# A change to a kernel

A Trainium2 kernel in raw Bass. Each change is traced through the code before it is run; then its result is given, and at the end why.

## The inputs

From the reference program:

~~~python
kernel_name = 'mk_adj_resnorm_d2_adj_r2_402dfb'
_drawn_inputs = setup_inputs
def setup_inputs(seed: int=0):
    np.random.seed(seed)
    _w = jnp.asarray
    def _rec_inputs():
        import jax
        import jax.numpy as jnp
        _gk = jax.random.key(seed)
        x = -0.0005207 + 1.001 * jax.random.normal(jax.random.fold_in(_gk, 1), (8192, 128), jnp.float32)
        _a = jax.random.bernoulli(jax.random.fold_in(_gk, 2), 0.000976562, (8192, 8192))
        _a = jnp.logical_or(_a, jnp.swapaxes(_a, -1, -2))
        _a = jnp.logical_or(_a, jnp.eye(8192, dtype=bool))
        _af = _a.astype(jnp.float32)
        _af = _af * jax.random.uniform(jax.random.fold_in(_gk, 3), (8192, 8192), jnp.float32, 0.05, 1)
        adj = _af
        return (x, adj)
    x, adj = _rec_inputs()
    def _L0_gnn_setup():
        import jax, jax.numpy as jnp
        import numpy as np
        N = 8192
        F_IN = 128
        F_OUT = 128
        key = jax.random.key(seed)
        k1, k2, k3, k4 = jax.random.split(key, 4)
        x = jax.random.normal(k1, (N, F_IN), dtype=jnp.float32)
        adj = jax.random.uniform(k2, (N, N), dtype=jnp.float32)
        bound = 1.0 / np.sqrt(2 * F_IN)
        W = jax.random.uniform(k3, (F_OUT, 2 * F_IN), minval=-bound, maxval=bound, dtype=jnp.float32)
        b = jax.random.uniform(k4, (F_OUT,), minval=-bound, maxval=bound, dtype=jnp.float32)
        return {'x': x, 'adj': adj, 'W': W, 'b': b}
    _L0_gnn_all = _L0_gnn_setup()
    _L0_gnn_in = {k: v for k, v in _L0_gnn_all.items() if k in ('W', 'b')}
    del _L0_gnn_all
    def _L1_gnn_setup():
        import jax, jax.numpy as jnp
        import numpy as np
        N = 4096
        IN_DIM = 128
        OUT_DIM = 128
        EDGE_P = 0.002
        key = jax.random.key(seed)
        k1, k2, k3, k4 = jax.random.split(key, 4)
        H = jax.random.normal(k1, (N, IN_DIM), dtype=jnp.float32)
        A = (jax.random.uniform(k2, (N, N)) < EDGE_P).astype(jnp.float32)
        limit = np.sqrt(6.0 / (IN_DIM + OUT_DIM)).astype(np.float32)
        W = jax.random.uniform(k3, (OUT_DIM, IN_DIM), minval=-limit, maxval=limit, dtype=jnp.float32)
        bound = 1.0 / np.sqrt(IN_DIM)
        b = jax.random.uniform(k4, (OUT_DIM,), minval=-bound, maxval=bound, dtype=jnp.float32)
        return {'H': H, 'A': A, 'W': W, 'b': b}
    _L1_gnn_all = _L1_gnn_setup()
    _L1_gnn_in = {k: v for k, v in _L1_gnn_all.items() if k in ('W', 'b')}
    del _L1_gnn_all
    return {'x': x, 'adj': adj, 'L0_gnn_W': _L0_gnn_in['W'], 'L0_gnn_b': _L0_gnn_in['b'], 'L1_gnn_W': _L1_gnn_in['W'], 'L1_gnn_b': _L1_gnn_in['b']}
def setup_inputs(seed=0):
    import zlib
    import numpy as np
    out = dict(_drawn_inputs(seed))
    spreads = {}
    factors = {}
    for name, (base, spread) in spreads.items():
        noise = np.random.default_rng([zlib.crc32(name.encode()), seed]).standard_normal(out[name].shape)
        drawn = base * np.exp(spread * noise) if base else spread * noise
        out[name] = jnp.asarray(drawn.astype(out[name].dtype))
    for name, factor in factors.items():
        out[name] = (out[name] * factor).astype(out[name].dtype)
    return out
~~~

## The kernel

This version passes the check below. Parts that the changes do not touch are left out, as marked.

~~~python
import concourse.bass as bass
from concourse import mybir
from contextlib import ExitStack
P = 128
F = 128
MB = 512
KC = MB // P
NB = 16
SB = 4
TILE = KC * MB
RAW = 4
STAGED = 4
LAST = F - 1
EPS = 1e-5
TINY = 1.2e-38
def row_steps(row):
    s, r = divmod(row, SB)
    fresh = [("F", row, j) for j in range(SB * s, NB)]
    double = [("D", row, j) for j in range(SB * s)]
    late = [("L", SB * u + r, SB * (s - 1) + v) for u in range(s) for v in range(SB)]
    mixed = fresh[:8]
    for n, step in enumerate(double):
        mixed += [step, late[n]] + fresh[8 + n:9 + n]
    return mixed + fresh[8 + len(double):]
def last_steps():
    c = NB - SB
    head = [(0, c), (0, c + 1), (0, c + 2), (1, c), (1, c + 1), (1, c + 2), (0, c + 3), (2, c), (1, c + 3),
            (2, c + 1), (2, c + 2), (2, c + 3)]
    return [("X", *at) for at in head + [(i, j) for i in range(3, NB) for j in range(c, NB)]]
STEPS = [step for row in range(NB) for step in row_steps(row)] + last_steps()
COUNT = len(STEPS)
END0 = [max(t for t, (kind, i, _) in enumerate(STEPS) if i == row and kind in "FD") for row in range(NB)]
OWN = {row: max(t for t, (kind, i, _) in enumerate(STEPS) if i == row and kind == "D") for row in range(SB, NB)}
END1 = [max(t for t, (kind, i, _) in enumerate(STEPS) if i == row and kind == "X") for row in range(NB)]
LATE = [t for t, (kind, _, _) in enumerate(STEPS) if kind == "L"]
GROUPS = [LATE[n:n + SB] for n in range(0, len(LATE), SB)]
DIAGONAL = [t for t, (kind, i, j) in enumerate(STEPS) if kind in "LX" and i == j]
def two_layers(nc, tiles, x_t, w0_t, w1_t, b0, b1, eye, out):
    fp32, fp32r = mybir.dt.float32, mybir.dt.float32r
    ALU, ACT = mybir.AluOpType, mybir.ActivationFunctionType
    x1_spill = nc.dram_tensor("x1_spill", (NB, P, MB), fp32, kind="Internal").ap()
    low_spill = nc.dram_tensor("low_spill", (NB, P, MB), fp32, kind="Internal").ap()
    out_v = out.rearrange("(i c p) f -> i p c f", c=KC, p=P)
    def loads(t):
        return t // RAW + (t % RAW > 0)
    def ended0(t):
        return [row for row in range(NB) if END0[row] == t]
    def owned(t):
        return [row for row in OWN if OWN[row] == t]
    def ended1(t):
        return [row for row in range(NB) if END1[row] == t]
    def grouped(t):
        return [n for n in range(len(GROUPS)) if GROUPS[n][-1] == t]
    ctx = ExitStack()
    with ctx:
        def sb(name, shape, dt=fp32):
            return ctx.enter_context(nc.sbuf_tensor(name, shape, dt))
        def pb(name):
            return ctx.enter_context(nc.psum_tensor(name, [P, MB], fp32))
        def sem(name):
            return ctx.enter_context(nc.semaphore(name))
        def chunked(t):
            return t.rearrange("p (c f) -> p c f", c=KC)
        z_hi = sb("z_hi", [P, NB, KC, F], fp32r)
        z_lo = sb("z_lo", [P, NB, KC, F], fp32r)
        g_hi = sb("g_hi", [P, NB, KC, F], fp32r)
# ... lines 67 to 70 left out
        acc_t = sb("acc_t", [P, MB])
# ... lines 72 to 78 left out
        w1c = sb("w1c", [P, F])
# ... lines 80 to 85 left out
        minus_half = sb("minus_half", [P, 2 * KC])
        stats = sb("stats", [P, KC, 6])
# ... lines 88 to 92 left out
        dinv = sb("dinv", [P, NB * KC])
        mean_var2 = sb("mean_var2", [P, 3, KC, 2])
        pow_in2 = sb("pow_in2", [P, KC])
        rstd2 = sb("rstd2", [P, 3, KC])
# ... lines 97 to 100 left out
        x1_back = z_hi[:, :, :, :].bitcast(fp32)
        low_back = z_lo[:, :, :, :].bitcast(fp32).rearrange("p j c f -> p j (c f)")
        sum_t = [acc_t, wide]
        relu_v = chunked(low_late)
        h2 = [chunked(t[:, :]) for t in (h, x1, low_own)]
        acc0, acc1, own, ps_tr, late0, late1 = (pb(n) for n in ("acc0", "acc1", "own", "ps_tr", "late0", "late1"))
        acc = [acc0, acc1]
        late = [late0, late1]
        ps_z = [chunked(t[:, :]) for t in (late0, late1, ps_tr, own)]
        last_sum = [acc0, own, acc1]
        ps_out = [chunked(t[:, :]) for t in late]
        tr_v = chunked(ps_tr[:, :])
        s_warm = sem("acc_t_zeroed")
        s_chunk = [sem(f"first_tile_chunk{c}_loaded") for c in range(KC)]
        s_hi0 = sem("first_tile_chunks_a_hi_ready")
        s_wnld, s_wn = sem("wn_loaded"), sem("wn_shifted")
        s_const, s_fill = sem("const_loaded"), sem("constants_filled")
        s_w, s_w1fill, s_w1ld, s_mean, s_w1 = (sem(n) for n in ("ws_ready", "w1_room_filled", "w1_loaded",
                                                                "w1_mean_in_psum", "w1_centred"))
# ... lines 120 to 124 left out
        s_hifree, s_lofree = sem("a_hi_multiplied"), sem("a_lo_multiplied")
        s_xt, s_row, s_oa = sem("x_t_loaded"), sem("layer0_row_done"), sem("acc_t_ready")
        s_tr, s_h, s_stat = sem("h_in_psum"), sem("h_ready"), sem("stats_ready")
        s_rstd, s_gr, s_gh, s_g = sem("powers_ready"), sem("g_raw_ready"), sem("g_hi_ready"), sem("g_ready")
        s_x1, s_x1st = sem("x1_ready"), sem("x1_stored")
        s_own, s_ownst = sem("own_low_copied"), sem("own_low_stored")
        s_sum, s_latest = sem("late_low_copied"), sem("late_low_stored")
        s_back, s_x1last = sem("x1_and_low_back"), sem("last_x1_moved")
        s_acc, s_pj, s_relu = sem("row_sum_ready"), sem("row_projected"), sem("relu_ready")
        s_res, s_stat2, s_rstd2 = sem("residual_added"), sem("last_stats_ready"), sem("last_powers_ready")
        s_y = sem("y_ready")
        s_yst = [sem(f"y_stored{n}") for n in range(3)]
        s_ylast = sem("last_y_stored")
        s_dve, s_pool = sem("dve_step"), sem("pool_step")
        block = ctx.enter_context(nc.Block())
        @block.sync
        def _(sp):
            def load_x(j):
                if j >= STAGED:
                    sp.wait_ge(s_zp, j - STAGED + 1)
                sp.dma_start(staged[j % STAGED], x_t[:, j * MB:(j + 1) * MB]).then_inc(s_xs[j % STAGED], 16)
            sp.dma_start(wn_t[:, :], w0_t[F:2 * F, :]).then_inc(s_wnld, 16)
            load_x(0)
            for t, (_, row, col) in enumerate(STEPS):
                if 0 < t < NB:
                    load_x(t)
                if t >= RAW:
                    sp.wait_ge(s_lo, t - RAW + 1)
                n = t % RAW
                if t == 0:
                    for c in range(KC):
                        sp.dma_start(raw[:, c * MB:(c + 1) * MB], tiles[0, :, c * MB:(c + 1) * MB]
                                     ).then_inc(s_chunk[c], 16)
                else:
                    sp.dma_start(raw[:, n * TILE:(n + 1) * TILE], tiles[row * NB + col, :, :]).then_inc(s_raw[n], 16)
            sp.wait_ge(s_y, NB)
            n = (NB - 1) % 3
            sp.dma_start(out_v[NB - 1, :, :, :], h2[n]).then_inc(s_ylast, 16)
            for n in range(3):
                sp.wait_ge(s_yst[n], 16 * len(range(n, NB - 1, 3)))
            sp.wait_ge(s_ylast, 16)
        @block.scalar
        def _(act):
            def round_z(j):
                act.wait_ge(s_zp, j + 1)
                nc.scalar.activation(z_hi[:, j, :, 0:LAST], ps_z[j % len(ps_z)][:, :, 0:LAST], ACT.Copy
                                     ).then_inc(s_zh, 1)
            def round_tile(t):
                n = t % RAW
                act.wait_ge(s_raw[n], 16 * loads(t))
                if t in DIAGONAL:
                    act.wait_ge(s_diag, DIAGONAL.index(t) + 1)
                if t >= 2:
                    act.wait_ge(s_hifree, t - 1)
                    act.wait_ge(s_lo, t - 1)
                nc.scalar.activation(a_hi[:, t % 2, :, :],
                                     raw[:, n * TILE:(n + 1) * TILE].rearrange("p (c m) -> p c m", c=KC),
                                     ACT.Copy).then_inc(s_hi, 1)
            def round_first():
                for c in range(KC):
                    act.wait_ge(s_chunk[c], 16)
                    done = nc.scalar.activation(a_hi[:, 0, c, :], raw[:, c * MB:(c + 1) * MB], ACT.Copy)
                    done.then_inc(s_hi0 if c < KC - 1 else s_hi, 1)
            def copy_row(row):
                act.wait_ge(s_row, row + 1)
                nc.scalar.activation(acc_t[:, :], acc[row % 2][:, :], ACT.Identity, bias=b0_col[:, 0:1]
                                     ).then_inc(s_oa, 1)
            def copy_own(row):
                act.wait_ge(s_lofree, OWN[row] + 1)
                if row == SB:
                    act.wait_ge(s_w1, 1)
                else:
                    act.wait_ge(s_ownst, 16 * (row - SB))
                nc.scalar.activation(low_own[:, :], own[:, :], ACT.Copy).then_inc(s_own, 1)
            def fetch_h(row):
                act.wait_ge(s_tr, row + 1)
                if row > 0:
                    act.wait_ge(s_x1, row)
                nc.scalar.activation(h_v[:, :, 0:LAST], tr_v[:, :, 0:LAST], ACT.Copy).then_inc(s_h, 1)
            def round_g(row):
                act.wait_ge(s_gr, row + 1)
                nc.scalar.activation(g_hi[:, row, :, :], g_raw, ACT.Copy).then_inc(s_gh, 1)
            def relu(row):
                act.wait_ge(s_pj, row + 1)
                if row == 0:
                    act.wait_ge(s_latest, 16 * len(GROUPS))
                else:
                    act.wait_ge(s_res, row)
                for c in range(KC):
                    k = row * KC + c
                    done = nc.scalar.activation(relu_v[:, c, :], ps_out[row % 2][:, c, :], ACT.Relu,
                                                scale=dinv[:, k:k + 1])
                done.then_inc(s_relu, 1)
            def finish(row):
                act.wait_ge(s_rstd2, row + 1)
                n = row % 3
                for c in range(KC):
                    done = nc.scalar.activation(h2[n][:, c, :], h2[n][:, c, :], ACT.Identity,
                                                bias=shift2[:, n, c:c + 1], scale=rstd2[:, n, c:c + 1])
                done.then_inc(s_y, 1)
            round_z(0)
            round_first()
            round_z(1)
            for t in range(1, COUNT + 9):
# ... lines 229 to 233 left out
                    copy_row(row)
                for row in owned(t - 2):
                    copy_own(row)
                for row in ended0(t - 3):
                    fetch_h(row)
                for row in ended1(t - 3):
                    relu(row)
                for row in ended0(t - 6):
                    round_g(row)
                for row in ended1(t - 8):
                    finish(row)
        @block.vector
        def _(dve):
            def step_done(op, n):
                op.then_inc(s_dve, 1)
                dve.wait_ge(s_dve, n)
            nc.vector.memset(acc_t[:, :], 0.0).then_inc(s_warm, 1)
            dve.wait_ge(s_wnld, 16)
            nc.vector.tensor_scalar(wn_t[:, 0:LAST], wn_t[:, 0:LAST], wn_t[:, LAST:F], None, ALU.subtract
                                    ).then_inc(s_wn, 1)
            nc.vector.memset(z_hi[:, :, :, LAST:F].bitcast(fp32), 1.0)
            nc.vector.memset(z_lo[:, :, :, LAST:F].bitcast(fp32), 0.0)
            nc.vector.memset(eps[:, :], EPS)
            nc.vector.memset(minus_one[:, :], -1.0)
            nc.vector.memset(minus_half[:, :], -0.5).then_inc(s_fill, 1)
            def rest_of_z(j):
                dve.wait_ge(s_zh, j + 1)
                nc.vector.tensor_tensor(z_lo[:, j, :, 0:LAST], ps_z[j % len(ps_z)][:, :, 0:LAST],
                                        z_hi[:, j, :, 0:LAST].bitcast(fp32), ALU.subtract).then_inc(s_z, 1)
            def prepare_self():
                dve.wait_ge(s_const, 4 * 16)
                nc.vector.tensor_scalar(ws_t[:, 0:LAST], ws_t[:, 0:LAST], ws_t[:, LAST:F], None, ALU.subtract)
                nc.vector.tensor_scalar(not_last[:, :], ident[:, LAST:P], -1.0, 1.0, ALU.mult, ALU.add)
# ... lines 267 to 272 left out
            def room_for_w1():
                nc.vector.memset(h_v[:, :, LAST:F], 0.0)
                nc.vector.memset(averager, 1.0 / F)
                nc.vector.memset(b1_row, 0.0).then_inc(s_w1fill, 1)
            START = 4
            def centre_w1():
                dve.wait_ge(s_mean, 1)
                step_done(nc.vector.tensor_tensor(w1c[:, :], w1_raw, own[:, 0:F], ALU.subtract), START + 1)
                nc.vector.scalar_tensor_tensor(w1c[:, :], w1c[:, :], not_last[:, 0:1], b1_row, ALU.mult, ALU.add
                                               ).then_inc(s_w1, 1)
            def add_one(t):
                n = t % RAW
                dve.wait_ge(s_raw[n], 16 * loads(t))
                across = raw[:, n * TILE:n * TILE + KC * (MB + P)].rearrange("p (c m) -> p c m", c=KC)[:, :, 0:P]
                nc.vector.tensor_tensor(across, across, ident[:, :].unsqueeze(1).to_broadcast([P, KC, P]), ALU.add
                                        ).then_inc(s_diag, 1)
            def rest_of_tile(t):
                dve.wait_ge(s_hi, t + 1)
                if t >= 2:
                    dve.wait_ge(s_lofree, t - 1)
                n = t % RAW
                nc.vector.tensor_tensor(a_lo[:, t % 2, :, :],
                                        raw[:, n * TILE:(n + 1) * TILE].rearrange("p (c m) -> p c m", c=KC),
                                        a_hi[:, t % 2, :, :].bitcast(fp32), ALU.subtract).then_inc(s_lo, 1)
            def rest_of_first():
                for c in range(KC):
                    if c < KC - 1:
                        dve.wait_ge(s_hi0, c + 1)
                    else:
                        dve.wait_ge(s_hi, 1)
                    done = nc.vector.tensor_tensor(a_lo[:, 0, c, :], raw[:, c * MB:(c + 1) * MB],
                                                   a_hi[:, 0, c, :].bitcast(fp32), ALU.subtract)
                done.then_inc(s_lo, 1)
            def statistics(from_h, into, step, signal):
                for c in range(KC):
                    done = nc.vector.bn_stats(stats[:, c, :], from_h[:, c, :])
                step_done(done, step)
                for c in range(KC):
                    done = nc.vector.bn_aggr(into[:, c, :], stats[:, c, :])
                done.then_inc(signal, 1)
            def measure(row):
                dve.wait_ge(s_h, row + 1)
                dve.wait_ge(s_w1fill, 1)
                if row > 0:
                    dve.wait_ge(s_rstd, row)
                nc.vector.tensor_scalar(deg_pos[:, :], tr_v[:, :, LAST], 0.0, None, ALU.is_gt)
                nc.vector.tensor_scalar(pow_in[:, KC:2 * KC], tr_v[:, :, LAST], TINY, None, ALU.max)
                statistics(h_v, mean_var, START + row + (row > 0), s_stat)
            def scale_g(row):
                dve.wait_ge(s_rstd, row + 1)
                nc.vector.tensor_tensor(g_raw[:, :, 0:LAST], h_v[:, :, 0:LAST],
                                        g_scale[:, :].unsqueeze(2).to_broadcast([P, KC, LAST]), ALU.mult
                                        ).then_inc(s_gr, 1)
            def rest_of_g(row):
                dve.wait_ge(s_gh, row + 1)
                nc.vector.tensor_tensor(g_lo[:, row, :, :], g_raw, g_hi[:, row, :, :].bitcast(fp32), ALU.subtract
                                        ).then_inc(s_g, 1)
            def normalise(row):
                if row > 0:
                    dve.wait_ge(s_x1st, 16 * row)
                for c in range(KC):
                    done = nc.vector.tensor_scalar(x1_v[:, c, :], h_v[:, c, :], mean_var[:, c, 0:1],
                                                   pow_out[:, c:c + 1], ALU.subtract, ALU.mult)
                done.then_inc(s_x1, 1)
            def copy_late(n):
                dve.wait_ge(s_lofree, GROUPS[n][-1] + 1)
                if n > 0:
                    dve.wait_ge(s_latest, 16 * n)
                nc.vector.tensor_copy(low_late, late[n % 2][:, :]).then_inc(s_sum, 1)
            def add_low(row):
                dve.wait_ge(s_lofree, END1[row] + 1)
                if row == 0:
                    dve.wait_ge(s_back, 16 * (2 * NB - 1))
                if row >= 2:
                    dve.wait_ge(s_pj, row - 1)
                nc.vector.tensor_tensor(sum_t[row % 2][:, :], last_sum[row % 3][:, :], low_back[:, row, :], ALU.add
                                        ).then_inc(s_acc, 1)
            def residual(row):
                dve.wait_ge(s_relu, row + 1)
                if row >= 3:
                    dve.wait_ge(s_yst[row % 3], 16 * (row // 3))
                elif row == 2:
                    dve.wait_ge(s_ownst, 16 * (NB - SB))
                elif row == 1:
                    dve.wait_ge(s_x1last, 16)
                nc.vector.tensor_tensor(h2[row % 3], relu_v, x1_back[:, row, :, :], ALU.add).then_inc(s_res, 1)
            def measure_last(row):
                dve.wait_ge(s_res, row + 1)
                statistics(h2[row % 3], mean_var2[:, row % 3, :, :], START + NB + row + 1, s_stat2)
            rest_of_z(0)
            rest_of_first()
            rest_of_z(1)
            for t in range(1, COUNT + 5):
                if t < COUNT:
                    rest_of_tile(t)
                if t + 2 in DIAGONAL:
# ... lines 369 to 372 left out
                    prepare_self()
                if t == NB + 1:
                    room_for_w1()
                if t == NB + 8:
                    centre_w1()
                for row in ended1(t - 1):
                    add_low(row)
                for n in grouped(t - 2):
                    copy_late(n)
                for row in ended0(t - 3):
                    measure(row)
                for row in ended1(t - 3):
                    residual(row)
                for row in ended1(t - 4):
                    measure_last(row)
                for row in ended0(t - 5):
                    scale_g(row)
                for row in ended0(t - 6):
                    rest_of_g(row)
                for row in ended0(t - 7):
                    normalise(row)
        @block.gpsimd
        def _(pool):
            pool.wait_ge(s_zp, 3)
            pool.dma_start(ws_t[:, :], w0_t[0:F, :]).then_inc(s_const, 16)
            pool.dma_start(ident[:, :], eye).then_inc(s_const, 16)
            pool.dma_start(b0_col[:, :], b0).then_inc(s_const, 16)
            pool.dma_start(b0_last[:, :], b0[LAST:F, :].to_broadcast([P, 1])).then_inc(s_const, 16)
            pool.dma_start(wide[:, :], x_t[:, 0:MB]).then_inc(s_xt, 16)
            pool.wait_ge(s_fill, 1)
            def load_w1():
                pool.wait_ge(s_w1fill, 1)
                pool.dma_start(w1_raw, w1_t).then_inc(s_w1ld, 16)
                pool.dma_start(b1_row[LAST:F, :], b1).then_inc(s_w1ld, 16)
            def powers(row):
                pool.wait_ge(s_stat, row + 1)
                nc.gpsimd.tensor_tensor(pow_in[:, 0:KC], mean_var[:, :, 1], eps[:, :], ALU.add).then_inc(s_pool, 1)
                pool.wait_ge(s_pool, 3 * row + 1)
                nc.gpsimd.tensor_tensor(pow_out[:, :], pow_in[:, :], minus_half[:, :], ALU.pow).then_inc(s_pool, 1)
                pool.wait_ge(s_pool, 3 * row + 2)
                at = dinv[:, row * KC:(row + 1) * KC]
                nc.gpsimd.tensor_tensor(at, pow_out[:, KC:2 * KC], deg_pos[:, :], ALU.mult).then_inc(s_pool, 1)
                pool.wait_ge(s_pool, 3 * row + 3)
                nc.gpsimd.tensor_copy(g_raw[:, :, LAST], at)
                nc.gpsimd.tensor_tensor(g_scale[:, :], pow_out[:, 0:KC], at, ALU.mult).then_inc(s_rstd, 1)
            def store_own(row):
                pool.wait_ge(s_own, row - SB + 1)
                pool.dma_start(low_spill[row, :, :], low_own[:, :]).then_inc(s_ownst, 16)
            def store_x1(row):
                pool.wait_ge(s_x1, row + 1)
                pool.dma_start(x1_spill[row, :, :], x1[:, :]).then_inc(s_x1st, 16)
            def load_xt(row):
                pool.wait_ge(s_g, row)
                pool.dma_start(wide[:, :], x_t[:, row * MB:(row + 1) * MB]).then_inc(s_xt, 16)
            def store_late(n):
                row = STEPS[GROUPS[n][0]][1]
                pool.wait_ge(s_sum, n + 1)
                if n < SB:
                    pool.dma_start(low_spill[row, :, :], low_late).then_inc(s_latest, 16)
                else:
                    pool.wait_ge(s_latest, 16 * n)
                    if row >= SB:
                        pool.wait_ge(s_ownst, 16 * (row - SB + 1))
                    pool.dma_start(low_spill[row, :, :], low_late, accum_op=ALU.add).then_inc(s_latest, 16)
            def x1_back_in(t, col):
                pool.wait_ge(s_lofree, t + 1)
                pool.wait_ge(s_x1st, 16 * (col + 1))
                pool.dma_start(x1_back[:, col, :, :].rearrange("p c f -> p (c f)"), x1_spill[col, :, :]
                               ).then_inc(s_back, 16)
            def low_back_in(t, col, groups):
                pool.wait_ge(s_lofree, t + 1)
                pool.wait_ge(s_latest, 16 * groups)
                if col >= SB:
                    pool.wait_ge(s_ownst, 16 * (col - SB + 1))
                pool.dma_start(low_back[:, col, :], low_spill[col, :, :]).then_inc(s_back, 16)
            def move_last_x1():
                pool.wait_ge(s_x1, NB)
                pool.dma_start(x1_back[:, NB - 1, :, :].rearrange("p c f -> p (c f)"), x1[:, :]
                               ).then_inc(s_x1last, 16)
            def powers_last(row):
                n = row % 3
                pool.wait_ge(s_stat2, row + 1)
                nc.gpsimd.tensor_tensor(pow_in2[:, :], mean_var2[:, n, :, 1], eps[:, :], ALU.add)
                nc.gpsimd.tensor_tensor(shift2[:, n, :], mean_var2[:, n, :, 0], minus_one[:, :], ALU.mult
                                        ).then_inc(s_pool, 1)
                pool.wait_ge(s_pool, 3 * NB + 2 * row + 1)
                nc.gpsimd.tensor_tensor(rstd2[:, n, :], pow_in2[:, :], minus_half[:, 0:KC], ALU.pow
                                        ).then_inc(s_pool, 1)
                pool.wait_ge(s_pool, 3 * NB + 2 * row + 2)
                nc.gpsimd.tensor_tensor(shift2[:, n, :], shift2[:, n, :], rstd2[:, n, :], ALU.mult
                                        ).then_inc(s_rstd2, 1)
            def store_y(row):
                pool.wait_ge(s_y, row + 1)
                pool.dma_start(out_v[row, :, :, :], h2[row % 3]).then_inc(s_yst[row % 3], 16)
            held = [(t, col) for t, (kind, row, col) in enumerate(STEPS) if row == NB - 1 and kind in "FD"]
            full = {SB * u + SB - 1: len(GROUPS) - NB // SB + 2 + u for u in range(NB // SB - 1)}
            for t in range(COUNT + 9):
                if t == NB + 1:
                    load_w1()
                for row in owned(t - 2):
                    store_own(row)
                for n in grouped(t - 2):
                    store_late(n)
                for row in ended0(t - 3):
                    powers(row)
                for row in ended0(t - 7):
                    store_x1(row)
                    if row + 1 < NB:
                        load_xt(row + 1)
                    else:
                        move_last_x1()
                for at, col in held:
                    if t == max(at + 2, END0[NB - 2] + 9) and col < NB - 1:
                        x1_back_in(at, col)
                        if col not in full:
                            low_back_in(at, col, len(GROUPS) - NB // SB + 1)
                for col in full:
                    if t == GROUPS[full[col] - 1][-1] + 4:
                        low_back_in(END0[NB - 1], col, full[col])
                if t == END0[NB - 1] + 3:
                    low_back_in(END0[NB - 1], NB - 1, len(GROUPS))
                for row in ended1(t - 4):
                    powers_last(row)
                for row in ended1(t - 8):
                    if row < NB - 1:
                        store_y(row)
        @block.tensor
        def _(pe):
            def warm_up():
                pe.wait_ge(s_warm, 1)
                for _ in range(3):
                    nc.tensor.matmul(acc1[:, 0:2 * P], acc_t[:, 0:P], acc_t[:, 0:2 * P], start=True, stop=True)
            def project_x(j):
                pe.wait_ge(s_xs[j % STAGED], 16 * (j // STAGED + 1))
                if j >= len(ps_z):
                    pe.wait_ge(s_z, j - len(ps_z) + 1)
                for c in range(KC):
                    done = nc.tensor.matmul(ps_z[j % len(ps_z)][:, c, :], staged[j % STAGED][:, c * P:(c + 1) * P],
                                            wn_t[:, :], start=True, stop=True)
                done.then_inc(s_zp, 1)
            def high(bank, t, hi, lo, first):
                for c in range(KC):
                    for part in (lo, hi):
                        done = nc.tensor.matmul(bank[:, :], part[:, c, :], a_hi[:, t % 2, c, :],
                                                start=first and c == 0 and part is lo, stop=False)
                return done
            def low(bank, t, hi, final):
                for c in range(KC):
                    done = nc.tensor.matmul(bank[:, :], hi[:, c, :], a_lo[:, t % 2, c, :], start=False,
                                            stop=final and c == KC - 1)
                return done
            def add_x(row):
                if row == 0:
                    pe.wait_ge(s_w, 1)
                pe.wait_ge(s_xt, 16 * (row + 1))
                nc.tensor.matmul(acc[row % 2][:, :], ws_t[:, :], wide[:, :], start=False, stop=True
                                 ).then_inc(s_row, 1)
            def turn_row(row):
                pe.wait_ge(s_oa, row + 1)
                if row > 0:
                    pe.wait_ge(s_stat, row)
                for c in range(KC):
                    done = nc.tensor.transpose(ps_tr[:, c * P:(c + 1) * P], acc_t[:, c * P:(c + 1) * P], ident[:, :])
                done.then_inc(s_tr, 1)
            def mean_of_w1():
                pe.wait_ge(s_w1ld, 2 * 16)
                nc.tensor.matmul(own[:, 0:F], averager, w1_raw, start=True, stop=True).then_inc(s_mean, 1)
            def project_row(row):
                pe.wait_ge(s_acc, row + 1)
                if row < 2:
                    pe.wait_ge(s_sum, len(GROUPS))
                else:
                    pe.wait_ge(s_relu, row - 1)
                for c in range(KC):
                    done = nc.tensor.matmul(ps_out[row % 2][:, c, :], sum_t[row % 2][:, c * P:(c + 1) * P], w1c[:, :],
                                            start=True, stop=True)
                done.then_inc(s_pj, 1)
            def first_tile():
                pe.wait_ge(s_z, 1)
                for c in range(KC):
                    if c < KC - 1:
                        pe.wait_ge(s_hi0, c + 1)
                    else:
                        pe.wait_ge(s_hi, 1)
                    for part in (z_lo, z_hi):
                        done = nc.tensor.matmul(acc0[:, :], part[:, 0, c, :], a_hi[:, 0, c, :],
                                                start=c == 0 and part is z_lo, stop=False)
                done.then_inc(s_hifree, 1)
                project_x(1)
                pe.wait_ge(s_lo, 1)
                low(acc0, 0, z_hi[:, 0, :, :], False).then_inc(s_lofree, 1)
            def layer0_tile(t, row, col, double):
                if t in (END0[row - 1] + 1, END0[row - 1] + 2) and row >= 2:
                    pe.wait_ge(s_oa, row - 1)
                if row == 0:
                    pe.wait_ge(s_z, col + 1)
                pe.wait_ge(s_hi, t + 1)
                z = z_hi[:, col, :, :], z_lo[:, col, :, :]
                g = g_hi[:, col, :, :], g_lo[:, col, :, :]
                opens = STEPS[t - 1][1] != row and STEPS[t][2] == SB * (row // SB)
                done = high(acc[row % 2], t, *z, opens)
                if double:
                    if col == 0:
                        if row == SB:
                            pe.wait_ge(s_w1, 1)
                        else:
                            pe.wait_ge(s_own, row - SB)
                    if row % SB == 0:
                        pe.wait_ge(s_g, col + 1)
                    done = high(own, t, *g, col == 0)
                done.then_inc(s_hifree, 1)
                pe.wait_ge(s_lo, t + 1)
                done = low(acc[row % 2], t, z[0], False)
                if double:
                    done = low(own, t, g[0], t == OWN[row])
                done.then_inc(s_lofree, 1)
                if t == END0[row]:
                    add_x(row)
            def late_tile(t, col):
                n, v = divmod(LATE.index(t), SB)
                if v == 0 and n >= 2:
                    pe.wait_ge(s_sum, n - 1)
                pe.wait_ge(s_g, col + 1)
                pe.wait_ge(s_hi, t + 1)
                high(late[n % 2], t, g_hi[:, col, :, :], g_lo[:, col, :, :], v == 0).then_inc(s_hifree, 1)
                pe.wait_ge(s_lo, t + 1)
                low(late[n % 2], t, g_hi[:, col, :, :], v == SB - 1).then_inc(s_lofree, 1)
            def last_tile(t, row, col):
                bank = last_sum[row % 3]
                if col == NB - SB:
                    if row == 1:
                        pe.wait_ge(s_own, NB - SB)
                    elif row == 2:
                        pe.wait_ge(s_oa, NB)
                    elif row >= 3:
                        pe.wait_ge(s_acc, row - 2)
                if row < 3:
                    pe.wait_ge(s_g, col + 1)
                pe.wait_ge(s_hi, t + 1)
                high(bank, t, g_hi[:, col, :, :], g_lo[:, col, :, :], col == NB - SB).then_inc(s_hifree, 1)
                pe.wait_ge(s_lo, t + 1)
                low(bank, t, g_hi[:, col, :, :], col == NB - 1).then_inc(s_lofree, 1)
            warm_up()
            pe.wait_ge(s_wn, 1)
            project_x(0)
            first_tile()
            project_x(2)
            for t in range(1, COUNT + 2):
                if t < COUNT:
                    kind, row, col = STEPS[t]
                    if kind in "FD":
                        layer0_tile(t, row, col, kind == "D")
# ... lines 625 to 629 left out
                    project_x(t + 2)
                if t == NB + 6:
                    mean_of_w1()
                for row in ended0(t - 1):
                    turn_row(row)
                for row in ended1(t - 1):
                    project_row(row)
def kernel(x, adj, L0_gnn_W, L0_gnn_b, L1_gnn_W, L1_gnn_b):
    import numpy as np
    import concourse.bacc as bacc
    from concourse.bass_utils import run_bass_kernel_spmd
    x, adj, w0, w1, b0, b1 = (np.asarray(a) for a in (x, adj, L0_gnn_W, L1_gnn_W, L0_gnn_b, L1_gnn_b))
    n, nb = x.shape[0], x.shape[0] // MB
    tiles = adj.reshape(nb, MB, nb, KC, P).transpose(0, 2, 4, 3, 1)
    arrays = {
        "tiles": np.ascontiguousarray(tiles).reshape(nb * nb, P, KC * MB),
        "x_t": np.ascontiguousarray(x.T),
        "w0_t": np.ascontiguousarray(w0.T),
        "w1_t": np.ascontiguousarray(w1.T),
        "b0": np.ascontiguousarray(b0.reshape(F, 1)),
        "b1": np.ascontiguousarray(b1.reshape(1, F)),
        "eye": np.eye(P, dtype=np.float32),
    }
    nc = bacc.Bacc("TRN2", target_bir_lowering=False, num_devices=1)
    fp32 = mybir.dt.float32
    args = [nc.dram_tensor(name, a.shape, fp32, kind="ExternalInput").ap() for name, a in arrays.items()]
    out = nc.dram_tensor("out", (n, F), fp32, kind="ExternalOutput").ap()
    two_layers(nc, *args, out)
    result = run_bass_kernel_spmd(nc, [arrays], core_ids=[0])
    return result.results[0]["out"]
~~~

## The check

Each version is built for the chip and then run in the instruction-level simulator with its race detector on. The run must end, and the outputs must be finite and agree with the reference within bounds. A version can fail by a data race, a semaphore race, a deadlock, NaN or inf, wrong values, a read of memory that it has not written, or a refusal by the build. The simulator fills memory that was never written with NaN and refuses most reads of bytes that still belong to an earlier tile.

## Change 1, to the kernel above

~~~diff
--- before.py
+++ after.py
@@ -24,8 +24,8 @@
     return mixed + fresh[8 + len(double):]
 def last_steps():
     c = NB - SB
-    head = [(0, c), (0, c + 1), (0, c + 2), (1, c), (1, c + 1), (1, c + 2), (0, c + 3), (2, c), (1, c + 3),
-            (2, c + 1), (2, c + 2), (2, c + 3)]
+    head = [(0, c), (0, c + 1), (0, c + 2), (1, c), (1, c + 1), (1, c + 2), (2, c), (0, c + 3), (2, c + 1),
+            (1, c + 3), (2, c + 2), (2, c + 3)]
     return [("X", *at) for at in head + [(i, j) for i in range(3, NB) for j in range(c, NB)]]
 STEPS = [step for row in range(NB) for step in row_steps(row)] + last_steps()
 COUNT = len(STEPS)
@@ -34,6 +34,7 @@
 END1 = [max(t for t, (kind, i, _) in enumerate(STEPS) if i == row and kind == "X") for row in range(NB)]
 LATE = [t for t, (kind, _, _) in enumerate(STEPS) if kind == "L"]
 GROUPS = [LATE[n:n + SB] for n in range(0, len(LATE), SB)]
+SCALE = [7] * (NB - 1) + [6]
 DIAGONAL = [t for t, (kind, i, j) in enumerate(STEPS) if kind in "LX" and i == j]
 def two_layers(nc, tiles, x_t, w0_t, w1_t, b0, b1, eye, out):
     fp32, fp32r = mybir.dt.float32, mybir.dt.float32r
@@ -45,6 +46,8 @@
         return t // RAW + (t % RAW > 0)
     def ended0(t):
         return [row for row in range(NB) if END0[row] == t]
+    def scaled(t):
+        return [row for row in range(NB) if END0[row] + SCALE[row] == t]
     def owned(t):
         return [row for row in OWN if OWN[row] == t]
     def ended1(t):
@@ -108,9 +111,10 @@
         late = [late0, late1]
         ps_z = [chunked(t[:, :]) for t in (late0, late1, ps_tr, own)]
         last_sum = [acc0, own, acc1]
+        last_out = [late1, ps_tr, own, acc1]
         ps_out = [chunked(t[:, :]) for t in late]
         tr_v = chunked(ps_tr[:, :])
-        s_warm = sem("acc_t_zeroed")
+        s_warm = sem("zeros_ready")
         s_chunk = [sem(f"first_tile_chunk{c}_loaded") for c in range(KC)]
         s_hi0 = sem("first_tile_chunks_a_hi_ready")
         s_wnld, s_wn = sem("wn_loaded"), sem("wn_shifted")
@@ -129,12 +133,17 @@
         s_x1, s_x1st = sem("x1_ready"), sem("x1_stored")
         s_own, s_ownst = sem("own_low_copied"), sem("own_low_stored")
         s_sum, s_latest = sem("late_low_copied"), sem("late_low_stored")
-        s_back, s_x1last = sem("x1_and_low_back"), sem("last_x1_moved")
+        s_x1back, s_x1last = sem("x1_back"), sem("last_x1_moved")
+        s_lowback, s_lowlast = sem("low_back"), sem("last_low_back")
+        s_lowfull = [sem(f"full_low{u}_back") for u in range(NB // SB - 1)]
         s_acc, s_pj, s_relu = sem("row_sum_ready"), sem("row_projected"), sem("relu_ready")
         s_res, s_stat2, s_rstd2 = sem("residual_added"), sem("last_stats_ready"), sem("last_powers_ready")
         s_y = sem("y_ready")
         s_yst = [sem(f"y_stored{n}") for n in range(3)]
         s_ylast = sem("last_y_stored")
+        s_sumc, s_pjc, s_reluc, s_resc, s_yhalf = (sem(n) for n in ("last_row_sum_chunk", "last_row_projected_chunk",
+                                                                    "last_row_relu_chunk", "last_row_residual_chunk",
+                                                                    "last_row_half_ready"))
         s_dve, s_pool = sem("dve_step"), sem("pool_step")
         block = ctx.enter_context(nc.Block())
         @block.sync
@@ -157,12 +166,13 @@
                                      ).then_inc(s_chunk[c], 16)
                 else:
                     sp.dma_start(raw[:, n * TILE:(n + 1) * TILE], tiles[row * NB + col, :, :]).then_inc(s_raw[n], 16)
-            sp.wait_ge(s_y, NB)
-            n = (NB - 1) % 3
-            sp.dma_start(out_v[NB - 1, :, :, :], h2[n]).then_inc(s_ylast, 16)
+            half = KC // 2
+            for c in (0, half):
+                sp.wait_ge(s_yhalf, c // half + 1)
+                sp.dma_start(out_v[NB - 1, :, c:c + half, :], h2[(NB - 1) % 3][:, c:c + half, :]).then_inc(s_ylast, 16)
             for n in range(3):
                 sp.wait_ge(s_yst[n], 16 * len(range(n, NB - 1, 3)))
-            sp.wait_ge(s_ylast, 16)
+            sp.wait_ge(s_ylast, 2 * 16)
         @block.scalar
         def _(act):
             def round_z(j):
@@ -215,6 +225,13 @@
                     done = nc.scalar.activation(relu_v[:, c, :], ps_out[row % 2][:, c, :], ACT.Relu,
                                                 scale=dinv[:, k:k + 1])
                 done.then_inc(s_relu, 1)
+            def relu_last():
+                act.wait_ge(s_res, NB - 1)
+                for c in range(KC):
+                    act.wait_ge(s_pjc, c + 1)
+                    k = (NB - 1) * KC + c
+                    nc.scalar.activation(relu_v[:, c, :], last_out[c][:, 0:F], ACT.Relu, scale=dinv[:, k:k + 1]
+                                         ).then_inc(s_reluc, 1)
             def finish(row):
                 act.wait_ge(s_rstd2, row + 1)
                 n = row % 3
@@ -237,17 +254,21 @@
                 for row in ended0(t - 3):
                     fetch_h(row)
                 for row in ended1(t - 3):
-                    relu(row)
-                for row in ended0(t - 6):
+                    if row < NB - 1:
+                        relu(row)
+                    else:
+                        relu_last()
+                for row in scaled(t - 1):
                     round_g(row)
                 for row in ended1(t - 8):
-                    finish(row)
+                    if row < NB - 1:
+                        finish(row)
         @block.vector
         def _(dve):
             def step_done(op, n):
                 op.then_inc(s_dve, 1)
                 dve.wait_ge(s_dve, n)
-            nc.vector.memset(acc_t[:, :], 0.0).then_inc(s_warm, 1)
+            nc.vector.memset(g_hi[:, NB - 1, :, :].bitcast(fp32), 0.0).then_inc(s_warm, 1)
             dve.wait_ge(s_wnld, 16)
             nc.vector.tensor_scalar(wn_t[:, 0:LAST], wn_t[:, 0:LAST], wn_t[:, LAST:F], None, ALU.subtract
                                     ).then_inc(s_wn, 1)
@@ -342,7 +363,11 @@
             def add_low(row):
                 dve.wait_ge(s_lofree, END1[row] + 1)
                 if row == 0:
-                    dve.wait_ge(s_back, 16 * (2 * NB - 1))
+                    dve.wait_ge(s_lowback, 16 * (NB - NB // SB))
+                elif row == NB - 1:
+                    dve.wait_ge(s_lowlast, 16)
+                elif row % SB == SB - 1:
+                    dve.wait_ge(s_lowfull[row // SB], 16)
                 if row >= 2:
                     dve.wait_ge(s_pj, row - 1)
                 nc.vector.tensor_tensor(sum_t[row % 2][:, :], last_sum[row % 3][:, :], low_back[:, row, :], ALU.add
@@ -355,10 +380,41 @@
                     dve.wait_ge(s_ownst, 16 * (NB - SB))
                 elif row == 1:
                     dve.wait_ge(s_x1last, 16)
+                else:
+                    dve.wait_ge(s_x1back, 16 * (NB - 1))
                 nc.vector.tensor_tensor(h2[row % 3], relu_v, x1_back[:, row, :, :], ALU.add).then_inc(s_res, 1)
             def measure_last(row):
                 dve.wait_ge(s_res, row + 1)
                 statistics(h2[row % 3], mean_var2[:, row % 3, :, :], START + NB + row + 1, s_stat2)
+            def last_row():
+                row, n = NB - 1, (NB - 1) % 3
+                dve.wait_ge(s_lofree, END1[row] + 1)
+                dve.wait_ge(s_pj, row - 1)
+                for c in range(KC):
+                    at = slice(c * P, (c + 1) * P)
+                    nc.vector.tensor_tensor(sum_t[row % 2][:, at], last_sum[n][:, at], low_back[:, row, at], ALU.add
+                                            ).then_inc(s_sumc, 1)
+                dve.wait_ge(s_yst[n], 16 * (row // 3))
+                for c in range(KC):
+                    dve.wait_ge(s_reluc, c + 1)
+                    nc.vector.tensor_tensor(h2[n][:, c, :], relu_v[:, c, :], x1_back[:, row, c, :], ALU.add
+                                            ).then_inc(s_resc, 1)
+                    if c > 0:
+                        dve.wait_ge(s_resc, c)
+                        nc.vector.bn_stats(stats[:, c - 1, :], h2[n][:, c - 1, :])
+                dve.wait_ge(s_resc, KC)
+                step_done(nc.vector.bn_stats(stats[:, KC - 1, :], h2[n][:, KC - 1, :]), START + NB + row + 1)
+                for c in range(KC):
+                    done = nc.vector.bn_aggr(mean_var2[:, n, c, :], stats[:, c, :])
+                step_done(done, START + NB + row + 2)
+                dve.wait_ge(s_rstd2, row)
+                nc.vector.tensor_scalar(pow_in2[:, :], mean_var2[:, n, :, 1], EPS, None, ALU.add).then_inc(s_stat2, 1)
+                dve.wait_ge(s_rstd2, row + 1)
+                for c in range(KC):
+                    done = nc.vector.tensor_scalar(h2[n][:, c, :], h2[n][:, c, :], mean_var2[:, n, c, 0:1],
+                                                   rstd2[:, n, c:c + 1], ALU.subtract, ALU.mult)
+                    if c % 2 == 1:
+                        done.then_inc(s_yhalf, 1)
             rest_of_z(0)
             rest_of_first()
             rest_of_z(1)
@@ -376,21 +432,26 @@
                 if t == NB + 8:
                     centre_w1()
                 for row in ended1(t - 1):
-                    add_low(row)
+                    if row < NB - 1:
+                        add_low(row)
                 for n in grouped(t - 2):
                     copy_late(n)
                 for row in ended0(t - 3):
                     measure(row)
                 for row in ended1(t - 3):
-                    residual(row)
+                    if row < NB - 1:
+                        residual(row)
                 for row in ended1(t - 4):
-                    measure_last(row)
-                for row in ended0(t - 5):
+                    if row < NB - 1:
+                        measure_last(row)
+                for row in scaled(t):
                     scale_g(row)
-                for row in ended0(t - 6):
+                for row in scaled(t - 1):
                     rest_of_g(row)
-                for row in ended0(t - 7):
+                for row in scaled(t - 2):
                     normalise(row)
+                if t == COUNT:
+                    last_row()
         @block.gpsimd
         def _(pool):
             pool.wait_ge(s_zp, 3)
@@ -438,13 +499,13 @@
                 pool.wait_ge(s_lofree, t + 1)
                 pool.wait_ge(s_x1st, 16 * (col + 1))
                 pool.dma_start(x1_back[:, col, :, :].rearrange("p c f -> p (c f)"), x1_spill[col, :, :]
-                               ).then_inc(s_back, 16)
-            def low_back_in(t, col, groups):
+                               ).then_inc(s_x1back, 16)
+            def low_back_in(t, col, groups, signal):
                 pool.wait_ge(s_lofree, t + 1)
                 pool.wait_ge(s_latest, 16 * groups)
                 if col >= SB:
                     pool.wait_ge(s_ownst, 16 * (col - SB + 1))
-                pool.dma_start(low_back[:, col, :], low_spill[col, :, :]).then_inc(s_back, 16)
+                pool.dma_start(low_back[:, col, :], low_spill[col, :, :]).then_inc(signal, 16)
             def move_last_x1():
                 pool.wait_ge(s_x1, NB)
                 pool.dma_start(x1_back[:, NB - 1, :, :].rearrange("p c f -> p (c f)"), x1[:, :]
@@ -461,10 +522,15 @@
                 pool.wait_ge(s_pool, 3 * NB + 2 * row + 2)
                 nc.gpsimd.tensor_tensor(shift2[:, n, :], shift2[:, n, :], rstd2[:, n, :], ALU.mult
                                         ).then_inc(s_rstd2, 1)
+            def power_of_last():
+                pool.wait_ge(s_stat2, NB)
+                nc.gpsimd.tensor_tensor(rstd2[:, (NB - 1) % 3, :], pow_in2[:, :], minus_half[:, 0:KC], ALU.pow
+                                        ).then_inc(s_rstd2, 1)
             def store_y(row):
                 pool.wait_ge(s_y, row + 1)
                 pool.dma_start(out_v[row, :, :, :], h2[row % 3]).then_inc(s_yst[row % 3], 16)
             held = [(t, col) for t, (kind, row, col) in enumerate(STEPS) if row == NB - 1 and kind in "FD"]
+            held_by = {col: t for t, col in held}
             full = {SB * u + SB - 1: len(GROUPS) - NB // SB + 2 + u for u in range(NB // SB - 1)}
             for t in range(COUNT + 9):
                 if t == NB + 1:
@@ -475,7 +541,7 @@
                     store_late(n)
                 for row in ended0(t - 3):
                     powers(row)
-                for row in ended0(t - 7):
+                for row in scaled(t - 2):
                     store_x1(row)
                     if row + 1 < NB:
                         load_xt(row + 1)
@@ -485,23 +551,27 @@
                     if t == max(at + 2, END0[NB - 2] + 9) and col < NB - 1:
                         x1_back_in(at, col)
                         if col not in full:
-                            low_back_in(at, col, len(GROUPS) - NB // SB + 1)
+                            low_back_in(at, col, len(GROUPS) - NB // SB + 1, s_lowback)
                 for col in full:
-                    if t == GROUPS[full[col] - 1][-1] + 4:
-                        low_back_in(END0[NB - 1], col, full[col])
-                if t == END0[NB - 1] + 3:
-                    low_back_in(END0[NB - 1], NB - 1, len(GROUPS))
-                for row in ended1(t - 4):
-                    powers_last(row)
+                    if t == GROUPS[full[col] - 1][-1] + 5:
+                        low_back_in(held_by[col], col, full[col], s_lowfull[col // SB])
+                if t == END0[NB - 1] + 4:
+                    low_back_in(END0[NB - 1], NB - 1, len(GROUPS), s_lowlast)
+                if t == COUNT + 3:
+                    power_of_last()
                 for row in ended1(t - 8):
                     if row < NB - 1:
                         store_y(row)
+                for row in ended1(t - 4):
+                    if row < NB - 1:
+                        powers_last(row)
         @block.tensor
         def _(pe):
-            def warm_up():
-                pe.wait_ge(s_warm, 1)
-                for _ in range(3):
-                    nc.tensor.matmul(acc1[:, 0:2 * P], acc_t[:, 0:P], acc_t[:, 0:2 * P], start=True, stop=True)
+            def keep_busy(times):
+                zeros = g_hi[:, NB - 1, :, :]
+                for _ in range(times):
+                    nc.tensor.matmul(acc1[:, :], zeros[:, 0, :], zeros.rearrange("p c f -> p (c f)"),
+                                     start=True, stop=True)
             def project_x(j):
                 pe.wait_ge(s_xs[j % STAGED], 16 * (j // STAGED + 1))
                 if j >= len(ps_z):
@@ -561,6 +631,13 @@
                 project_x(1)
                 pe.wait_ge(s_lo, 1)
                 low(acc0, 0, z_hi[:, 0, :, :], False).then_inc(s_lofree, 1)
+            def project_last():
+                pe.wait_ge(s_relu, NB - 2)
+                pe.wait_ge(s_acc, NB - 1)
+                for c in range(KC):
+                    pe.wait_ge(s_sumc, c + 1)
+                    nc.tensor.matmul(last_out[c][:, 0:F], sum_t[(NB - 1) % 2][:, c * P:(c + 1) * P], w1c[:, :],
+                                     start=True, stop=True).then_inc(s_pjc, 1)
             def layer0_tile(t, row, col, double):
                 if t in (END0[row - 1] + 1, END0[row - 1] + 2) and row >= 2:
                     pe.wait_ge(s_oa, row - 1)
@@ -612,9 +689,11 @@
                 high(bank, t, g_hi[:, col, :, :], g_lo[:, col, :, :], col == NB - SB).then_inc(s_hifree, 1)
                 pe.wait_ge(s_lo, t + 1)
                 low(bank, t, g_hi[:, col, :, :], col == NB - 1).then_inc(s_lofree, 1)
-            warm_up()
+            pe.wait_ge(s_warm, 1)
+            keep_busy(6)
             pe.wait_ge(s_wn, 1)
             project_x(0)
+            keep_busy(4)
             first_tile()
             project_x(2)
             for t in range(1, COUNT + 2):
@@ -633,7 +712,10 @@
                 for row in ended0(t - 1):
                     turn_row(row)
                 for row in ended1(t - 1):
-                    project_row(row)
+                    if row < NB - 1:
+                        project_row(row)
+                    else:
+                        project_last()
 def kernel(x, adj, L0_gnn_W, L0_gnn_b, L1_gnn_W, L1_gnn_b):
     import numpy as np
     import concourse.bacc as bacc
~~~

### Trace

1. Hunks in order.
- `head`: (2,c) now precedes (0,c+3), and (2,c+1) precedes (1,c+3).
- `SCALE`/`scaled`: move scale_g, round_g, rest_of_g, normalise, store_x1 and load_xt.
- `last_out`: banks late1, ps_tr, own, acc1. `s_warm` is renamed.
- `s_back` splits into s_x1back, s_lowback, s_lowlast and s_lowfull[3]; five last-row semaphores are new.
- Sync: row 15 is stored in two halves.
- Scalar: `relu_last`; finish is skipped for row 15.
- Vector: the zero memset moves to g_hi[15]; add_low and residual get new waits; `last_row` is new, and the three old calls are skipped for row 15.
- Pool: low_back_in takes a signal, fetch times move, `power_of_last` is new, and store_y precedes powers_last.
- Tensor: `keep_busy` replaces warm_up; `project_last` is new.

2. Positions. Let b be the first X step. Row 15 has 4 fresh, 12 double and 12 late steps, and ends with a late one. So END0[15]=b-2 and the last late step is b-1. There are 4*(0+4+8+12)=96 late steps, so GROUPS has 24. END1[0]=b+7, END1[1]=b+9, END1[14]=COUNT-5, END1[15]=COUNT-1.

3. Does the head order open a bank too early? (2,c) at b+6 opens acc1 after `pe.wait_ge(s_oa, NB)`, so copy_row(15) has finished reading acc1. Row 0 sits in acc0 and row 1 in own. The three banks are distinct, so interleaving clears nobody's bits.

4. SCALE. For rows below 15, scale_g runs at END0+7 and normalise and store_x1 at END0+9. The next row ends at least 16 steps later, and fetch_h(row+1) waits s_x1. For row 15, scale_g is at b+4 and rest_of_g at b+5. The first tile needing s_g 16 is (0,c+3) at b+7. The powers come at pool trip b+1, after store_late(23), whose s_sum 24 comes from DVE trip b+1. No cycle appears.

5. Warm-up. `nc.vector.memset(g_hi[:, NB - 1, :, :].bitcast(fp32), 0.0).then_inc(s_warm, 1)` precedes `pe.wait_ge(s_warm, 1)`. The output is 512 columns, one bank, in acc1. Row 1 later starts acc1 on the same engine. g_hi[15] is overwritten by round_g(15), long after a chain through s_tr from PE. Closed.

6. Split load counts. x1_back_in runs for cols 0..14, 15 increments of 16; residual(0) waits `16 * (NB - 1)`=240, the full total. Of cols 0..14, 3, 7 and 11 are in `full`, so s_lowback receives 12; add_low(0) waits 16*(16-4)=192, the full total. Cols 3, 7 and 11 signal s_lowfull[0..2], awaited by add_low(3), (7), (11). Totals are exact, so no partial count can pass.

7. Early fetch of cols 3, 7, 11: does `held_by[col]` free z_lo[col]? The last reader of z_lo[col] is row 15's tile at that step, and lofree follows its passes. Groups are 22, 23, 24, awaited by `pool.wait_ge(s_latest, 16 * groups)`. Closed.

8. Col 15: pool trip END0[15]+4=b+2 runs `low_back_in(END0[NB - 1], NB - 1, len(GROUPS), s_lowlast)`. Who waits s_lowlast? Only add_low, under `elif row == NB - 1: dve.wait_ge(s_lowlast, 16)`. The call is now `if row < NB - 1: add_low(row)`, so that branch is never reached. The row 15 reader is last_row: `last_sum[n][:, at], low_back[:, row, at]`. Its waits before that read are `dve.wait_ge(s_lofree, END1[row] + 1)` and `dve.wait_ge(s_pj, row - 1)`. Neither is incremented by the DMA. Earlier, add_low(0) waited for s_back 16*31, which included col 15; that wait went with the split.

9. Can another wait order it? Pool issues the col 11 load at GROUPS[23][-1]+5=b+4, after col 15, and DVE awaits s_lowfull[2] and store_y's s_yst. Those are completions of other DMAs. The Trainium skill's DMA page describes strongly ordered increments that could make such a wait late enough on one engine's traffic, but it also says a DMA's dependent must wait on that DMA's own completion semaphore, and that placing both on one queue is no substitute. The kernel itself follows that: store_late waits `s_latest, 16 * n` before its next accumulate. So the read of low_back[:, 15, :] has no semaphore edge to its write. In time the load is many tiles earlier, so values would probably be right, but the order is missing.

10. last_row, remaining hazards. sum_t[1] is wide; its last reader project_row(13) is covered by s_pj 14. h2[0] is covered by s_yst[0] 80, rows 0,3,6,9,12. pow_in2 waits s_rstd2 15, after powers_last(14). s_dve: row 14 ends at 35, then 36 and 37. s_stat2 reaches 15+1=16, as power_of_last expects; s_rstd2 then reaches 16.

11. project_last banks. late1 was read by relu(13), covered by s_relu 14; acc1 by add_low(14), covered by s_acc 15; own by add_low(13), earlier on DVE; ps_tr by row 15's statistics, earlier still. acc0 stays DVE's alone. Each chunk has its own bank, so no collision follows.

12. Cycle check at the end. last_row starts at DVE trip COUNT, after residual(14) at COUNT-2 and measure_last(14) at COUNT-1. relu_last needs s_res 15, which is met, then s_pjc from PE. finish(14) follows relu_last on ACT; power_of_last precedes store_y(14) at pool trip COUNT+3, so power_of_last does not wait for store_y(14). Sync gets two s_yhalf and two DMAs, 32 on s_ylast. The end comes.

13. Weighing. Counts, banks and the ending hold. One fault remains: low_back row 15 is written by a DMA whose only wait sits in a branch no longer called, and last_row reads it unordered. The race detector is expected to report that pair; the doubt is whether it credits a later same-queue completion. Forecast: a data race.

Verdict before the run: it fails with a data race (chance of passing: 14 in 100).

### Result

The version passed the check. It also gave the right result on a Trainium2 chip.

## Why change 1 passed

A near version failed with a data race:

~~~text
RaceCondition: Single-core race (core 0)
WRITE(z_lo) without proper synchronization with prior op READ(z_lo) which is PE instruction #6, but this WRITE is only synchronized with PE instructions through #0.
Prior Instruction I-5573 :  PE Matmult out=[dt.float32@acc1_set:[[512, 128], [1, 512]]] in=[dt.float32r@z_lo_set+7680:[[8192, 128], [1, 512]], dt.float32r@z_lo_set+7680:[[8192, 128], [1, 128]]] start_tensor_calc=True stop_tensor_calc=True tile_size=(128, 128) tile_position=(0, 0) 
Current Instruction I-2965 : DVE Memset out=[dt.float32@z_lo_set+127:[[8192, 128], [128, 64]]] mode=Const constant=0 
  F
~~~

From that version to this one (the hunks that bear on the fault; 6 others are left out):

~~~diff
--- before.py
+++ after.py
@@ -265,5 +269,5 @@
                 op.then_inc(s_dve, 1)
                 dve.wait_ge(s_dve, n)
-            nc.vector.memset(z_lo[:, NB - 1, :, :].bitcast(fp32), 0.0).then_inc(s_warm, 1)
+            nc.vector.memset(g_hi[:, NB - 1, :, :].bitcast(fp32), 0.0).then_inc(s_warm, 1)
             dve.wait_ge(s_wnld, 16)
             nc.vector.tensor_scalar(wn_t[:, 0:LAST], wn_t[:, 0:LAST], wn_t[:, LAST:F], None, ALU.subtract
@@ -526,10 +566,8 @@
                     if row < NB - 1:
                         powers_last(row)
-                    else:
-                        power_of_last()
         @block.tensor
         def _(pe):
             def keep_busy(times):
-                zeros = z_lo[:, NB - 1, :, :]
+                zeros = g_hi[:, NB - 1, :, :]
                 for _ in range(times):
                     nc.tensor.matmul(acc1[:, :], zeros[:, 0, :], zeros.rearrange("p c f -> p (c f)"),
~~~

Two places could have broken.

The warm-up operand: the near version zeroed and multiplied `z_lo[:, NB - 1, :, :]`. The message pairs a PE matmul reading `z_lo_set+7680` (15 × 512, column block 15) with a DVE memset from `z_lo_set+127` over 64 chunks. That is `nc.vector.memset(z_lo[:, :, :, LAST:F].bitcast(fp32), 0.0)`, which waits for no warm-up matmul. The two printed hunks move both uses to `g_hi[:, NB - 1, :, :]`. Its next writer, `round_g(15)`, waits `s_gr`, behind a chain through `s_tr` from later PE work.

`low_back[:, row, at]` in `last_row`: nothing waits `s_lowlast` now. The Pool queue issues column 15's load at b+2 and column 11's at b+4, and `add_low(11)` waits `dve.wait_ge(s_lowfull[row // SB], 16)`. By the Trainium skill's DMA page, all 16 engines post a GpSimd-issued DMA's increment, and each increment is a strongly ordered write landing after every earlier write from that engine. Column 11's full 16 therefore likely covers column 15. The same page also tells authors to wait on the first DMA's own semaphore. The simulator pass does not settle the chip; the chip run was right.

The trace in hindsight. The forecast was wrong. Step 9 failed: "the read of low_back[:, 15, :] has no semaphore edge to its write". It named the strongly ordered increments, then set them aside for the page's general advice, without applying the rule for GpSimd-issued DMAs. That rule has all 16 engines post, so a later full count is not the k = 1 case in which completion order fails. Step 13 repeats the error where it says that `last_row` reads row 15 "unordered".

The printed code gave the rest: both loads are on `pool`, column 15 is issued first, and DVE waits the later one's full 16 in `add_low(11)`, before `last_row`. A second covering wait is `residual(1)` on `s_x1last`, whose DMA is issued at b+6.

Step 8 is right that the `s_lowlast` branch is dead. Step 5 rightly closed the near version's fault. Its numbers, and those of steps 6 and 10, recount correctly.

To carry over. When a change drops a wait on one GpSimd-issued DMA, check whether the reader already waits for the full count of a later GpSimd-issued DMA on that queue before forecasting a race. When a warm-up borrows a buffer, list every later write to it, constant-column memsets included.
